# Causal attention, routed experts, second attention and FP4 gated feed-forward

A Trainium2 kernel in Tile, and a series of changes to it. Each change is traced through the code, then its result is given.

The kernel keeps each block's activations in `xs[b]`, runs a causal attention over groups of heads, routes every row to two experts through the DRAM tiles `x_rows` and `y_rows`, runs a second attention, and ends with a gated feed-forward on FP4-style block-scaled values. Matrix products run on TensorE into PSUM pools, while VectorE, ScalarE and GPSIMD do normalisation, softmax, gating and copies. In the first attention the dictionaries `soon`, `later` and `last_of` attach prologue, gate and send steps to numbered loop steps, so side work is interleaved with the scores in program order. Tile derives semaphores and slot waits from that program order. `in_order` and `Lane` add `NoSync` edges that keep a queue in code order, strictly for `dve`, `act` and `pool` in the first layer.

## The inputs

The reference program's inputs, by name, type and shape:

~~~text
L0_attn_hidden_states: float32 [16, 512, 128]
L0_attn_w_attn: float32 [384, 128]
L0_attn_b_attn: float32 [384]
L0_attn_w_proj: float32 [128, 128]
L0_attn_b_proj: float32 [128]
L0_ffn_Wg: float32 [128, 8]
L0_ffn_bg: float32 [8]
L0_ffn_W1: float32 [8, 128, 512]
L0_ffn_b1: float32 [8, 512]
L0_ffn_W2: float32 [8, 512, 128]
L0_ffn_b2: float32 [8, 128]
L1_attn_w_Q: float32 [128, 128]
L1_attn_w_K: float32 [128, 128]
L1_attn_w_V: float32 [128, 128]
L1_ffn_w_gate: float32 [352, 128]
L1_ffn_w_up: float32 [352, 128]
L1_ffn_w_down: float32 [128, 352]
~~~

## The kernel

This version passes the check below. Parts that the changes do not touch are left out, as marked.

~~~python
import math
from contextlib import ExitStack
import concourse.bass as bass
import concourse.tile as tile
from concourse import mybir
from concourse._compat import with_exitstack
F32 = mybir.dt.float32
BF16 = mybir.dt.bfloat16
I32 = mybir.dt.int32
F32R = mybir.dt.float32r
AF = mybir.ActivationFunctionType
ALU = mybir.AluOpType
AX = mybir.AxisListType
PSUM = bass.MemoryType.PSUM
P = 128
H = 16
D = 8
NI = 4
NS = 4
BLOCK = 16
EPS = 1e-5
MASKED = -float(2**30)
C_ID, C_MQ, C_MK, C_HM, C_ONE, C_REV, C_END = 0, 128, 256, 384, 388, 392, 400
def spare_row(i):
    return D * ((i + 1) % NI)
# ... lines 26 to 49 left out
):
    nc = tc.nc
    B, S, E = x_in.shape
    NC = S // P
    NE, _, DFF = w1.shape
    NF = DFF // P
    TS = 512
    CAP = B * S + TS
    NT = 2 * B * S // TS + NE - 1
    ROW = E + 3
    I = w_gate.shape[0]
    SCALE = float(D) ** -0.5
    cp = ctx.enter_context(tc.tile_pool(name="const", bufs=1))
    cst = cp.tile([P, C_END], F32, name="cst")
# ... lines 64 to 66 left out
    xs = [cp.tile([P, NC, E], F32, name=f"x{b}") for b in range(B)]
    def fetch(b):
        return nc.sync.dma_start(out=xs[b], in_=x_in[b].rearrange("(c p) e -> p c e", p=P))
    fetch(0)
    wqkv_sb = cp.tile([E, 3 * E], F32, name="wqkv_sb")
    nc.scalar.dma_start(out=wqkv_sb, in_=wqkv)
    bqk_sb = cp.tile([E, 2], F32, name="bqk_sb")
    nc.scalar.dma_start(out=bqk_sb, in_=bqk)
    bv_sb = cp.tile([E, 1], F32, name="bv_sb")
    nc.scalar.dma_start(out=bv_sb, in_=bv.rearrange("o e -> e o"))
    wproj_sb = cp.tile([E, E], F32, name="wproj_sb")
    nc.scalar.dma_start(out=wproj_sb, in_=wproj)
    bproj_sb = cp.tile([1, E], F32, name="bproj_sb")
    nc.scalar.dma_start(out=bproj_sb, in_=bproj)
    wg_sb = cp.tile([E, NE], F32, name="wg_sb")
    nc.gpsimd.dma_start(out=wg_sb, in_=wg)
    bg_bc = cp.tile([P, 1, NE], F32, name="bg_bc")
    nc.gpsimd.dma_start(out=bg_bc[:, 0, :], in_=bg.partition_broadcast(P))
    w1q_sb = cp.tile([E, 3 * E], F32, name="w1q_sb")
    for j, w in enumerate((wq1, wk1, wv1)):
        nc.gpsimd.dma_start(out=w1q_sb[:, j * E : (j + 1) * E], in_=w)
    IC = 4
    IP = I // IC
    cuts = [(i, min(P, I - i)) for i in range(0, I, P)]
    wgT = cp.tile([E, I], F32, name="wgT")
    wuT = cp.tile([E, I], F32, name="wuT")
    wdT = cp.tile([P, len(cuts), E], F32, name="wdT")
    ident_bf = cp.tile([P, P], BF16, name="ident_bf")
    nc.vector.tensor_copy(ident_bf, ident)
    mask_bf = cp.tile([P, 2, P], BF16, name="mask_bf")
# ... lines 97 to 99 left out
    mhalf = cp.tile([P, NC], F32, name="mhalf")
    nc.gpsimd.memset(mhalf, -0.5)
    ones = cp.tile([1, P], F32, name="ones")
    nc.gpsimd.memset(ones, 1.0)
    route = ctx.enter_context(tc.tile_pool(name="route", bufs=1, space=bass.MemoryType.DRAM))
    x_rows = route.tile([NE * CAP + TS, ROW], F32, name="x_rows")
    y_rows = route.tile([NT * TS, E], F32, name="y_rows")
    slots = cp.tile([P, B, 2, NC], I32, name="slots")
    backs = cp.tile([P, B, 2, NC], I32, name="backs")
    tri = cp.tile([P, 3, P], BF16, name="tri")
# ... lines 110 to 113 left out
    first = cp.tile([P, NE], F32, name="first")
# ... lines 115 to 117 left out
    free = cp.tile([P, NE], F32, name="free")
    nc.vector.tensor_copy(free, first)
    last = {}
    def in_order(ins, queue="pe", passing=False):
        if queue in last:
            tc.add_manual_dep(
                ins.ins, last[queue].name,
                mybir.DependencyInfo(
                    mybir.DependencyClass.NoSync, mybir.DependencyReason.DATA
                ),
                reason="in_order",
            )
        if not passing:
            last[queue] = ins.ins
        return ins
    class Lane:
        def __init__(self, engine, queue):
            self.engine, self.queue = engine, queue
        def __getattr__(self, name):
            f = getattr(self.engine, name)
            def call(*args, **kw):
                ins = f(*args, **kw)
                if self.queue in strict or self.queue in passing:
                    in_order(ins, self.queue, passing=self.queue not in strict)
                return ins
# ... lines 143 to 146 left out
    def layernorm_steps(pool, b, xn=None):
        xb = xs[b]
        st = {}
        def stats():
            t = pool.tile([P, NC, 6], F32, tag="ln_st", name="ln_st")
            for c in range(NC):
                vec.bn_stats(t[:, c, :], xb[:, c, :])
            st["t"] = t
        def moments():
            mv = pool.tile([P, NC, 2], F32, tag="ln_mv", name="ln_mv")
            for c in range(NC):
                vec.bn_aggr(mv[:, c, :], st["t"][:, c, :])
            ve = pool.tile([P, NC], F32, tag="ln_ve", name="ln_ve")
            vec.tensor_scalar(ve, mv[:, :, 1], EPS, None, ALU.add)
            rstd = pool.tile([P, NC], F32, tag="ln_rstd", name="ln_rstd")
            in_order(nc.gpsimd.tensor_tensor(rstd, ve, mhalf, ALU.pow), queue="pool")
            st["mv"], st["rstd"], st["ve"] = mv, rstd, ve
        def spread_of(tag):
            std = pool.tile([P, NC], F32, tag=tag, name=tag)
            in_order(nc.gpsimd.tensor_tensor(std, st["ve"], st["rstd"], ALU.mult), queue="pool")
            st["std"] = std
        def negate():
            nm = pool.tile([P, NC], F32, tag="ln_nm", name="ln_nm")
            vec.tensor_scalar(nm, st["mv"][:, :, 0], -1.0, None, ALU.mult)
            st["nm"] = nm
        def apply_all():
            to = pool.tile([P, NC, E], F32, tag="xn", name="xn")
# ... lines 174 to 179 left out
        def shift():
            nm = pool.tile([P, NC], F32, tag="ln_nm", name="ln_nm")
            vec.scalar_tensor_tensor(
                nm, st["mv"][:, :, 0], -1.0, st["rstd"], ALU.mult, ALU.mult
            )
            st["nm"] = nm
        def apply(part):
            if part == 0:
                st["to"] = (
                    pool.tile([P, NC, E], F32, tag="xn", name="xn") if xn is None else xn()
# ... lines 190 to 201 left out
    def layernorm(pool, b, xn=None, by_act=False, by=None, turns=False):
        xb = xs[b]
        st = pool.tile([P, NC, 6], F32, tag="ln_st", name="ln_st")
        mv = pool.tile([P, NC, 2], F32, tag="ln_mv", name="ln_mv")
# ... lines 206 to 211 left out
        ve = pool.tile([P, NC], F32, tag="ln_ve", name="ln_ve")
        nc.vector.tensor_scalar(ve, mv[:, :, 1], EPS, None, ALU.add)
        rstd = pool.tile([P, NC], F32, tag="ln_rstd", name="ln_rstd")
        in_order(nc.gpsimd.tensor_tensor(rstd, ve, mhalf, ALU.pow), queue="pool")
        nm = pool.tile([P, NC], F32, tag="ln_nm", name="ln_nm")
        nc.vector.tensor_scalar(nm, mv[:, :, 0], -1.0, None, ALU.mult)
        if xn is None:
            xn = pool.tile([P, NC, E], F32, tag="xn", name="xn")
# ... lines 220 to 238 left out
        return xn
    def mm(out, lhsT, rhs, start=True, stop=True):
        return in_order(nc.tensor.matmul(out, lhsT, rhs, start=start, stop=stop))
    def turn_to(out, src):
        return in_order(nc.tensor.transpose(out, src, ident))
    def transposed(pool, psum, src, tag, copy):
# ... lines 245 to 247 left out
        dst = pool.tile([P, S], F32, tag=tag, name=tag)
        copy(dst, ps)
        return dst
    def table(name, shape, dtype=F32):
        return cp.tile(shape, dtype, name=name)
# ... lines 253 to 256 left out
    NK = B * S // TS
    marks = table("marks", [P, 1, NK])
    nc.vector.tensor_scalar(marks, stepf[:, :, 0:NK], float(TS), None, ALU.mult)
    held = table("held", [P, NE, 1])
    over = table("over", [P, NE, NK + 1])
    nc.vector.memset(over, 0.0)
    owned = table("owned", [P, NE, 1])
    level = table("level", [P, NK, 1])
    ends = table("ends", [P, 2, NK])
    kth = table("kth", [P, NT, 1])
    spot = table("spot", [P, NT, 1])
    who = table("who", [P, NT, 1])
    code = table("code", [P, NT])
    row = table("row", [P, NT])
    plan = table("plan", [1, 2, NT], I32)
    zeros = table("zeros", [P, 1, ROW])
    nc.vector.memset(zeros, 0.0)
    def rows_of(t, at):
        return t[at, :].rearrange("(k p) e -> p k e", p=P)
    def summed(pair, n, at):
        u, d = 0, 1
        while d < n:
            vec.tensor_copy(at(1 - u, 0, d), at(u, 0, d))
            vec.tensor_tensor(at(1 - u, d, n), at(u, d, n), at(u, 0, n - d), ALU.add)
            u, d = 1 - u, 2 * d
        return u
    def plan_tiles(pool):
        past = pool.tile([P, NT, NK], BF16, name="past", bufs=1)
        has = pool.tile([P, 2, NT, NE], BF16, name="has", bufs=1)
        vec.tensor_tensor(held[:, :, 0], free, first, ALU.subtract)
        vec.tensor_tensor(
            over[:, :, 0:NK], held.to_broadcast([P, NE, NK]), marks.to_broadcast([P, NE, NK]),
            ALU.is_gt,
        )
        vec.tensor_reduce(owned, over, AX.X, ALU.add)
        vec.tensor_reduce(
            level, over[:, :, 0:NK].rearrange("p e k -> p k e"), AX.X, ALU.add
        )
        vec.tensor_copy(ends[:, 0, :], level[:, :, 0])
        u = summed(ends, NK, lambda u, i, j: ends[:, u, i:j])
        sofar = ends[:, u, :]
        wide = [P, NT, NK]
        stept = stepf.rearrange("p o t -> p t o")
        vec.tensor_tensor(
            past, stept.to_broadcast(wide), sofar.unsqueeze(1).to_broadcast(wide), ALU.is_ge
        )
        vec.tensor_reduce(kth, past, AX.X, ALU.add)
        vec.tensor_tensor(
            past, past, level.rearrange("p k o -> p o k").to_broadcast(wide), ALU.mult
        )
        vec.tensor_reduce(spot, past, AX.X, ALU.add)
        vec.tensor_tensor(spot, stept, spot, ALU.subtract)
        wide = [P, NT, NE]
        vec.tensor_tensor(
            has[:, 0], owned.rearrange("p e o -> p o e").to_broadcast(wide),
            kth.to_broadcast(wide), ALU.is_gt,
        )
        v = summed(has, NE, lambda u, i, j: has[:, u, :, i:j])
        vec.tensor_tensor(has[:, v], has[:, v], spot.to_broadcast(wide), ALU.is_le)
        vec.tensor_reduce(who, has[:, v], AX.X, ALU.add)
        vec.tensor_scalar(code, who[:, :, 0], -1.0, float(NE), ALU.mult, ALU.add)
        vec.tensor_tensor(
            has[:, 1 - v], rev.to_broadcast(wide), code.unsqueeze(2).to_broadcast(wide),
            ALU.is_equal,
        )
        mine = pool.tile(wide, F32, name="mine", tag="pt", bufs=12)
        vec.tensor_tensor(
            mine, has[:, 1 - v], held.rearrange("p e o -> p o e").to_broadcast(wide), ALU.mult
        )
        vec.tensor_reduce(spot, mine, AX.X, ALU.add)
        vec.tensor_scalar(spot, spot, -float(TS), 0.0, ALU.add, ALU.max)
        vec.tensor_scalar(kth, kth, float(TS), None, ALU.mult)
        vec.tensor_tensor(row, kth[:, :, 0], spot[:, :, 0], ALU.min)
        vec.scalar_tensor_tensor(row, who[:, :, 0], float(CAP), row, ALU.mult, ALU.add)
        vec.tensor_copy(plan[:, 0, :], row[0:1, :])
        vec.tensor_scalar(who, who, float(NE - 1), None, ALU.min)
        vec.tensor_copy(plan[:, 1, :], who[0:1, :, 0])
    def clear(e):
        in_order(nc.sync.dma_start(
            out=rows_of(x_rows, slice(e * CAP, e * CAP + TS)),
            in_=zeros.to_broadcast([P, TS // P, ROW]),
        ), queue="sp", passing=True)
    MAGIC, STEP = 1.5 * 2.0**22, 2.0**22 - 4
    def gate_steps(pool, for_dve, b0, NG, bias_gate):
        M = NG * NC
        st = {}
        def small(tag, n=NE, dtype=F32):
            t = pool.tile([P, 2 * NC, n], dtype, tag=tag, name=tag, bufs=1)
            return t[:, 0:M, :]
        def bc(t):
            return t.to_broadcast([P, M, NE])
        revs = rev.to_broadcast([P, M, NE])
        def rows_tile(u):
            st[u] = pool.tile([P, NC, ROW], F32, tag="xg", name="xg", bufs=3)
            return st[u]
        def norm(u):
            return layernorm_steps(pool, b0 + u, lambda: rows_tile(u))
        def logits(u, lane, rstd, raw):
            if u == 0:
                st["lg"] = small("g_lg")
            lg = st["lg"][:, u * NC : (u + 1) * NC, :]
            lane.tensor_tensor(lg, raw, bias_gate.to_broadcast([P, NC, NE]), ALU.add)
            lane.tensor_tensor(lg, lg, rstd.unsqueeze(2).to_broadcast([P, NC, NE]), ALU.mult)
            lane.tensor_tensor(lg, lg, bg_bc.to_broadcast([P, NC, NE]), ALU.add)
        def marked(p, k):
            m = small(f"g_m{k}", 1)
# ... lines 363 to 367 left out
        def placed(k):
            r = small(f"g_r{k}", 1)
            vec.tensor_reduce(r, st["eq"], AX.X, ALU.max)
            oh = small(f"g_oh{k}")
            vec.tensor_tensor(oh, revs, bc(r), ALU.is_equal)
            st["r", k], st["o", k] = r, oh
        def first_of_two():
            marked(st["lg"], 1)
            placed(1)
        def second_of_two():
            lg = st["lg"]
            vec.scalar_tensor_tensor(lg, st["o", 1], MASKED, lg, ALU.mult, ALU.add)
            marked(lg, 2)
        def second_placed():
            placed(2)
# ... lines 383 to 402 left out
        def taken():
            p3 = st["p3"]
            pos = small("g_eq")
            vec.tensor_tensor(pos, p3[:, 0:M, :], free.unsqueeze(1).to_broadcast([P, M, NE]), ALU.add)
            vec.tensor_tensor(free, pos[:, M - 1, :], p3[:, M, :], ALU.add)
            st["pos"] = pos
# ... lines 409 to 446 left out
    def fp4_steps(pool, b):
# ... lines 448 to 450 left out
        def blocks(t):
            return t.rearrange("p c (n k) -> p (c n) k", k=BLOCK)
        def moments():
            steps["moments"]()
            steps["negate"]()
        def largest():
            st["mx"] = pool.tile([P, S // BLOCK, 1], F32, tag="q_mx", name="q_mx")
            vec.tensor_reduce(
                st["mx"], blocks(ln["to"]), AX.X, ALU.max, apply_absolute_value=True
            )
        def scale():
            vec.tensor_scalar(scales[b], st["mx"], 1.0 / 6.0, 1e-12, ALU.mult, ALU.max)
        def inverse():
            rc = pool.tile([P, S // BLOCK, 1], F32, tag="q_rc", name="q_rc")
            vec.reciprocal(rc, scales[b])
            vec.tensor_scalar(rc, rc, 1.0 - 2.0**-23, None, ALU.mult)
            st["rc"] = rc
        def scaled():
            v = ln["to"]
            in_order(nc.gpsimd.tensor_tensor(
                blocks(v), blocks(v), st["rc"].to_broadcast(wide), ALU.mult
            ), queue="pool")
        def size():
            st["a"] = pool.tile([P, NC, E], F32, tag="q_a", name="q_a", bufs=1)
            act.activation(st["a"], ln["to"], AF.Abs, scale=STEP)
        def size_at_least():
            in_order(
                nc.gpsimd.tensor_scalar(st["a"], st["a"], MAGIC, None, ALU.max), queue="pool"
            )
        def to_grid(dst):
            in_order(
                nc.gpsimd.tensor_tensor(dst, st["a"], ln["to"], ALU.subtract), queue="pool"
            )
        return dict(
            stats=steps["stats"], moments=moments, apply=steps["apply_all"], largest=largest,
            scale=scale, inverse=inverse, scaled=scaled, size=size,
            least=size_at_least, down=lambda: to_grid(ln["to"]), grid=lambda: to_grid(grids[b]),
        )
    SM, SM_STEP = 4, 32
    def attention(layer):
        causal = layer == 0
        orders = ("dve", "act", "pool")
        if causal:
            strict.update(orders)
        else:
            strict.clear()
            passing.add("dve")
        w_sb = wqkv_sb if causal else w1q_sb
        actx = ExitStack()
        front = actx.enter_context(tc.tile_pool(name=f"attn{layer}", bufs=2))
        pool = front
        keep = actx.enter_context(tc.tile_pool(name=f"keep{layer}", bufs=1))
        dram = actx.enter_context(
            tc.tile_pool(name=f"dram{layer}", bufs=2, space=bass.MemoryType.DRAM)
        )
        ps_s = actx.enter_context(tc.tile_pool(name=f"ps_s{layer}", bufs=2, space=PSUM))
        ring = {}
        def own_ring():
            ps_c = actx.enter_context(tc.tile_pool(name=f"ps_c{layer}", bufs=4, space=PSUM))
            ring["act"] = lambda name: ps_c.tile([P, S], F32, tag="c", name=name)
        if causal:
            own_ring()
        NP = 8
        NHF = 4
        NQK = 4
        def for_dve(name):
            return ps_s.tile([P, 2, S], F32, tag="s", name=name)
        def for_act(name):
            return ring["act"](name)
        wp = keep.tile([E, 2, E], F32, name="wp")
        def weights_turned():
            for t in range(2):
                vec.tensor_copy(
                    wp[:, t, :].rearrange("e (j d p) -> e j d p", j=2, d=D),
                    w_sb[:, t * E : (t + 1) * E].rearrange("e (j p d) -> e j d p", j=2, d=D),
                )
        if causal:
            bp = keep.tile([E, 2], F32, name="bp")
# ... lines 529 to 533 left out
            bv_bc = keep.tile([E, P], F32, name="bv_bc")
            b_bc = keep.tile([P, 1, E], F32, name="b_bc")
            EG = E + NE
            wv = keep.tile([E, EG], F32, name="wv")
            wo = keep.tile([E, EG], F32, name="wo")
            bias_gate = keep.tile([P, 1, NE], F32, name="bias_gate")
            def turned_square(src, name):
                ps = for_dve("ps_w")[:, 0, 0:P]
                turn_to(ps, src)
                t = front.tile([P, S], F32, tag="av_sb", name=name)[:, 0:P]
                vec.tensor_copy(t, ps)
                return t
            def gate_weights():
                mean = front.tile([P, S], F32, tag="av_sb", name="mean")[:, 0:P]
                vec.memset(mean, 1.0 / E)
                ps = for_dve("ps_w")[:, 0, 0:NE]
                mm(ps, mean, wg_sb)
                vec.tensor_tensor(wv[:, E:EG], wg_sb, ps, ALU.subtract)
                vec.tensor_copy(wv[:, 0:E], w_sb[:, 2 * E : 3 * E])
            def projection_weights():
                vec.tensor_copy(bv_bc, bv_sb.to_broadcast([E, P]))
                ps = for_dve("ps_b")[:, 0, 0:P]
                mm(ps, bv_bc, wproj_sb, stop=False)
                mm(ps, ones, bproj_sb, start=False)
                vec.tensor_copy(b_bc[:, 0, :], ps)
                vec.tensor_copy(wo[:, 0:E], wproj_sb)
                for lhs, to in (
                    (turned_square(wproj_sb, "wprojT"), wo[:, E:EG]),
                    (turned_square(b_bc[:, 0, :], "b_T"), bias_gate[:, 0, :]),
                ):
                    ps = for_dve("ps_w")[:, 0, 0:NE]
                    mm(ps, lhs, wv[:, E:EG])
                    vec.tensor_copy(to, ps)
        pat = keep.tile([P, 1], F32, name="pat")
        def pattern():
            vec.tensor_reduce(pat, ident[:, SM::SM_STEP], AX.X, ALU.add)
            vec.tensor_scalar(pat, pat, -1.0, None, ALU.mult)
        zrow = dram.tile([4, 1, NC, P], F32, name="zrow", tag="zrow", bufs=1)
# ... lines 572 to 575 left out
        def strips(n, by_pool=False):
            q = keep.tile([P, NHF, S], F32R, name=f"q{n}")
            in_order(nc.gpsimd.memset(q.bitcast(F32), 0.0), queue="pool")
            k = keep.tile([P, NHF, S], F32R, name=f"k{n}")
            to, fill = k.rearrange("p n s -> p (n s)"), pat.to_broadcast([P, NHF * S])
            if by_pool:
                in_order(nc.gpsimd.tensor_copy(to, fill), queue="pool")
            else:
                vec.tensor_copy(to, fill)
            qs.append(q)
            ks.append(k)
        def value_columns(n):
            va = keep.tile([P, NC, H, 32], F32, name=f"va{n}")
            in_order(nc.gpsimd.memset(va, 0.0), queue="pool")
            in_order(nc.gpsimd.memset(va[:, :, :, D : D + 1], 1.0), queue="pool")
            vas.append(va)
        NV = 3 if causal else 2
# ... lines 593 to 595 left out
        def prologue(b):
            st = {}
            def norm():
                st["xn"] = layernorm(front, b, turns=True)
            def turn():
                st["xnT"] = transposed(front, for_act, st["xn"], "xnT", act.copy)
            def split(t):
# ... lines 603 to 609 left out
                hi = front.tile([P, S], F32R, tag="hi", name=f"hi{t}")
                lo = front.tile([P, S], F32R, tag="lo", name=f"lo{t}")
# ... lines 612 to 614 left out
                full = front.tile([P, S], F32, tag="full", name=f"full{t}", bufs=1)
# ... lines 616 to 622 left out
            def high(t):
                ps, hi, lo = st["split", t]
                act.activation(hi, ps, AF.Identity, bias=bp[:, t : t + 1])
# ... lines 626 to 631 left out
            def parted(t):
                parts = []
                for u, part in enumerate(st["split", t][1:]):
                    d = dram.tile([P, S], F32, tag=f"d{t}{u}", name=f"d{t}{u}")
# ... lines 636 to 638 left out
            def spread(hf, only=None):
# ... lines 640 to 654 left out
                mx = front.tile([P, NC, 2, NHF], F32, tag="mx", name="mx", bufs=3)
                halves[b, hf] = dict(q=qs[n], k=ks[n], mx=mx)
            def values():
# ... lines 658 to 679 left out
                raw = front.tile([P, NC, NE], F32, tag="raw", name="raw", bufs=4)
# ... lines 681 to 687 left out
            if causal:
                steps, ln = layernorm_steps(front, b)
                def moments():
                    steps["moments"]()
                    steps["spread_of"]("ln_sd")
                    steps["negate"]()
                def turn_it():
                    st["xn"] = ln["to"]
                    turn()
                def biased():
                    in_order(nc.gpsimd.tensor_tensor(
                        xs[b], xs[b], b_bc.to_broadcast([P, NC, E]), ALU.add
                    ), queue="pool")
                def first_moments():
                    steps["moments"]()
                    steps["shift"]()
# ... lines 704 to 712 left out
            def moments_of():
                steps["moments"]()
                steps["negate"]()
            def turn_of():
                st["xn"] = ln["to"]
                turn()
# ... lines 719 to 725 left out
        def strip(j):
            return slice(64 * j, 64 * (j + 1))
# ... lines 728 to 749 left out
        def part_max(b, hf):
            hv = halves[b, hf]
            ml = front.tile([P, NC, 2, 2, NHF], F32R, tag="ml", name="ml")
# ... lines 753 to 757 left out
        def put_max(b, hf):
# ... lines 759 to 762 left out
            R = 4 * NHF
            for c in range(NC):
                turn_to(ps[0:R, c * P : (c + 1) * P], flat[:, c, :])
            mT = front.tile([R, S], F32R, tag="mT", name="mT")
# ... lines 767 to 771 left out
        def main_parts(b, g):
# ... lines 773 to 776 left out
            def score(kc, pairs):
# ... lines 778 to 789 left out
                for j, ps in enumerate(tiles):
                    pt = pool.tile([P, S], F32, tag="pt", name="pt", bufs=12 if causal else 8)
# ... lines 792 to 817 left out
            def leave():
                t = pool.tile([P, S], F32, tag="av_sb", name="av_sb")
                act.copy(t, acc.pop(0))
                return t
            return score, attend, leave
        def divide(b, g, t):
            st = state[b]
            if g == 0:
                st["at"] = pool.tile([P, NC, E], F32, tag="at", name="at")
# ... lines 827 to 831 left out
            rec = pool.tile([P, NC * 4, 1], F32, tag="rec", name="rec")
# ... lines 833 to 840 left out
        def turn_back(b):
            if causal:
                state[b]["aT"] = transposed(pool, for_act, state[b]["at"], "aT", act.copy)
# ... lines 844 to 864 left out
        LEAD = 3
        G = 4
        groups = [(b, g) for b in range(B) for g in range(G)]
        def parts(blocks):
            return [(0, 1)] if causal and 2 * blocks * P <= S else [(0,), (1,)]
        def max_steps(n):
            if n >= len(groups):
                return []
            b, g = groups[n]
            return [
                [(lambda c=c, u=u: row_max(b, g, c, u)) for u in parts(c + 1)]
                for c in reversed(range(NC))
            ]
        def max_done(n, step=None):
            if n < len(groups) and n % 2 == 1:
                at = groups[n][0], (n % G) // 2
                if step is None:
                    part_max(*at)
                    put_max(*at)
                else:
                    soon.setdefault(step, []).append(lambda: part_max(*at))
                    later.setdefault(step + (not causal), []).append(lambda: put_max(*at))
        soon, later, last_of = {}, {}, {}
        pro = {}
        if causal:
            pro = {b: prologue(b) for b in range(3)}
            def run(b, *names):
                for name in names:
                    pro[b][name]()
            run(0, "stats", "first_moments")
            fetch(1)
            weights_turned()
            run(0, "apply0", "apply1", "turn", "both")
            pattern()
            strips(0)
            run(1, "stats", "first_moments")
            run(0, "low", "first")
            strips(1)
            run(0, "second")
            run(1, "apply0", "apply1", "turn", "both")
            run(1, "low")
            value_columns(0)
            run(0, "spread")
            strips(2)
            run(1, "first")
            def behind_first():
                gate_weights()
                run(0, "values")
                value_columns(1)
                run(1, "spread", "values")
                strips(3)
                run(1, "second")
                projection_weights()
                run(0, "biased")
                run(1, "biased")
                in_order(fetch(2), queue="sp")
            for b in range(3, B):
                at = max(NC * G * (b - 2) - 20, 0)
                later.setdefault(at, []).append(lambda b=b: fetch(b))
            for e in range(NE + 1):
                later.setdefault(6 + 2 * e, []).append(lambda e=e: clear(e))
            for n in range(LEAD):
                for fs in max_steps(n):
                    for f in fs:
                        f()
                if n == 0:
                    behind_first()
                if n == 2:
                    value_columns(2)
                    run(2, "stats", "moments")
                max_done(n)
            for b in range(2, B):
                if b not in pro:
                    pro[b] = prologue(b)
                T = NC * G * (b - 2)
                for name, at, when in (
                    ("stats", -13, later), ("moments", -9, later), ("apply", 2, later),
                    ("biased", 3, later), ("turn", 6, later), ("values", 7, later),
                    ("both", 10, last_of), ("low", 11, later), ("first", 13, later),
                    ("second", 16, later),
                ):
                    if T + at >= 0:
                        when.setdefault(T + at, []).append(pro[b][name])
        else:
            for b in range(2, B):
                T = NC * G * (b - 2)
# ... lines 951 to 962 left out
            def between(i, part, f):
                def run(misc):
                    ring["act"] = misc
                    f()
                hooks.setdefault((i, part), []).append(run)
# ... lines 968 to 977 left out
            for n in range(2):
                between(1 + n, 2, lambda n=n: strips(n))
            between(4, 2, lambda: value_columns(0))
            start(0, NE - 1)
            between(NE + 5, 0, pro[0]["values"])
            between(NE + 5, 2, pro[0]["second"])
            rows = [f for n in range(LEAD) for fs in max_steps(n) for f in fs]
            for m, f in enumerate(rows):
                between(NE + 6 + m // 3, m % 3, f)
            m = 2 * len(rows) // 3
            between(NE + 6 + m // 3, m % 3, lambda: max_done(1))
            start(1, 2 * NE - 1)
# ... lines 990 to 994 left out
            pool = actx.enter_context(tc.tile_pool(name="scores", bufs=2))
            keep = actx.enter_context(tc.tile_pool(name="keep", bufs=1))
            own_ring()
            for step, f in (
                (0, lambda: strips(2, True)), (1, pro[1]["first"]), (2, lambda: strips(3, True)),
                (3, pro[1]["second"]), (3, lambda: value_columns(1)), (6, pro[1]["values"]),
            ):
                later.setdefault(step, []).append(f)
        behind, left = [], []
        gate = {}
        def gate_after(b, step):
            ng = 2 if b < B - 4 else 1
            u = b % ng
            if u == 0:
                gate[0] = gate_steps(pool, for_dve, b, ng, bias_gate)
            f = gate[0]
            norm, ln = f["norm"](u)
            lane = gps if b < B - 2 else vec
            if ng == 2:
                steps = (
                    (1, 1), (2, 1), (3, 1), (4, 1), (9, 1), (10, 1), (9, 1), (10, 1), (11, 1),
                    (12, 1), (13, 1), (14, 0), (16, 1), (18, 1), (20, 1), (21, 1), (21, 1),
                )
            elif b < B - 2:
                steps = (
                    (1, 1), (2, 1), (3, 1), (4, 1), (9, 1), (10, 1), (6, 1), (7, 1), (8, 1),
                    (9, 1), (10, 1), (11, 0), (13, 1), (11, 1), (12, 1), (14, 1),
                )
            else:
                steps = (
                    (1, 1), (1, 1), (3, 1), (3, 1), (3, 2), (3, 2), (3, 2), (4, 1), (4, 1),
                    (4, 2), (5, 1), (6, 0), (5, 2), (6, 1), (6, 1), (5, 2),
                )
            todo = [
                norm["stats"], norm["moments"],
                lambda: f["logits"](u, lane, ln["rstd"], raws.pop(b)),
                norm["shift"], norm["apply0"], norm["apply1"],
            ]
            if u == ng - 1:
                todo += [
                    f["first_of_two"], f["second_of_two"], f["second_placed"], f["both"],
                    f["place"], f["taken"], f["shares"], lambda: f["slot"](1),
                    lambda: f["slot"](2),
                ]
                todo += [lambda v=v: f["fill"](v) for v in range(ng)]
            todo = list(zip(steps, todo))
            if u == ng - 1:
                d = max(steps)[0]
                rows = [(v, k, c) for v in range(ng) for k in range(2) for c in range(NC)]
                for m, r in enumerate(rows):
                    at = d + 1 + m
                    if b == B - 4:
                        at = 22 + m
                    elif b == B - 3:
                        at = 14 + m
                    todo.append(((at, 1), lambda r=r: f["send"](*r)))
                if b == B - 1:
                    todo.append(((d, 2), lambda: plan_tiles(pool)))
            whens = soon, later, last_of
            for (d, w), run in todo:
                whens[w].setdefault(step + d, []).append(run)
        def quantize_after(b, step):
            f = fp4_steps(front, b)
            if b == B - 1:
                return
            if b == B - 2:
                for name, d in zip(f, (2, 3, 4, 5, 5, 6, 7, 8, 9, 9, 10)):
                    later.setdefault(step + d, []).append(f[name])
                return
            for name, d in (
# ... lines 1065 to 1067 left out
            ):
                later.setdefault(step + d, []).append(f[name])
        maxima = []
        def first_maxima(now):
# ... lines 1072 to 1135 left out
    def quantized(pool, src, parts, n, dst, width=None, bufs=None):
        nb = n // BLOCK
        width = width or n
        def blocks(t):
            return t.rearrange("p (n k) -> p n k", k=BLOCK)
        def tmp(tag):
            t = pool.tile([P, width], F32, tag=f"{tag}{width}", name=f"{tag}{n}", bufs=bufs)
            return t[0:parts, 0:n]
        def small(tag):
            t = pool.tile([P, nb, 1], F32, tag=f"{tag}{n}", name=f"{tag}{n}")
            return t[0:parts]
        mx = small("q_mx")
        nc.vector.tensor_reduce(mx, blocks(src), AX.X, ALU.max, apply_absolute_value=True)
        sc = small("q_sc")
        nc.vector.tensor_scalar(sc, mx, 1.0 / 6.0, 1e-12, ALU.mult, ALU.max)
        rc = small("q_rc")
        nc.vector.reciprocal(rc, sc)
        nc.vector.tensor_scalar(rc, rc, 1.0 - 2.0**-23, None, ALU.mult)
        wide = [parts, nb, BLOCK]
        v = tmp("q_v")
        nc.gpsimd.tensor_tensor(blocks(v), blocks(src), rc.to_broadcast(wide), ALU.mult)
        a = tmp("q_r")
        nc.scalar.activation(a, v, AF.Abs, scale=STEP)
        t = tmp("q_t")
        nc.vector.scalar_tensor_tensor(t, a, MAGIC, v, ALU.max, ALU.subtract)
        nc.vector.scalar_tensor_tensor(t, a, MAGIC, t, ALU.max, ALU.subtract)
        nc.gpsimd.tensor_tensor(blocks(dst), blocks(t), sc.to_broadcast(wide), ALU.mult)
    def places_back(pool, b):
        NB = NK + 1
        if "back" not in tables:
            t = pool.tile([P, 2, NE, NB], F32, name="tile_at", bufs=1)
            vec.tensor_copy(t[:, 0], over)
            v = summed(t, NE, lambda u, i, j: t[:, u, i:j, :])
            t, o = t[:, v], t[:, 1 - v]
            vec.tensor_tensor(t, t, over, ALU.subtract)
            u = (NK - 1).bit_length() % 2
            vec.memset(o, 0.0)
            vec.tensor_tensor(
                o[:, :, 0:NK], ends[:, u, :].unsqueeze(1).to_broadcast([P, NE, NK]),
                level.rearrange("p k o -> p o k").to_broadcast([P, NE, NK]), ALU.subtract,
            )
            vec.tensor_tensor(t, t, o, ALU.add)
            number = pool.tile([P, NE, NB], I32, name="number", bufs=1)
            nc.gpsimd.iota(number, pattern=[[NB, NE], [1, NB]], base=0, channel_multiplier=0)
            nf = pool.tile([P, NE, NB], F32, name="nf", bufs=1)
            vec.tensor_copy(nf, number)
            vec.tensor_tensor(t, t, nf, ALU.subtract)
            vec.tensor_scalar(t, t, float(TS), None, ALU.mult)
            vec.tensor_scalar(held, held, -float(TS), 0.0, ALU.add, ALU.max)
            o = o[:, :, 0:NK]
            wide = [P, NE, NK]
            vec.tensor_tensor(
                o, marks.to_broadcast(wide), held.to_broadcast(wide), ALU.subtract
            )
            vec.scalar_tensor_tensor(
                t[:, :, 0:NK], o, 0.0, t[:, :, 0:NK], ALU.max, ALU.add
            )
            tables["back"] = t, nf
        t, nf = (x.rearrange("p e k -> p (e k)").unsqueeze(1) for x in tables["back"])
        few = [P, 2 * NC, 1]
        wide = [P, 2 * NC, NE * NB]
        own = slots[:, b].rearrange("p k c -> p (k c)").unsqueeze(2)
        q = pool.tile(few, I32, tag="pb_q", name="pb_q", bufs=1)
        vec.tensor_scalar(q, own, TS.bit_length() - 1, None, ALU.logical_shift_right)
        qf = pool.tile(few, F32, tag="pb_f", name="pb_f", bufs=1)
        vec.tensor_copy(qf, q)
        hit = pool.tile(wide, F32, tag="pb_hit", name="pb_hit", bufs=1)
        vec.tensor_tensor(hit, nf.to_broadcast(wide), qf.to_broadcast(wide), ALU.is_equal)
        vec.tensor_tensor(hit, hit, t.to_broadcast(wide), ALU.mult)
        vec.tensor_reduce(qf, hit, AX.X, ALU.add)
        at = pool.tile(few, F32, tag="pb_at", name="pb_at", bufs=1)
# ... lines 1207 to 1210 left out
    def collect_steps(pool, b, k):
        st = {}
        def gather():
            got = pool.tile([P, NC, E], F32, tag="got", name="got")
# ... lines 1215 to 1223 left out
        def add():
            in_order(nc.gpsimd.tensor_tensor(xs[b], xs[b], st["got"], ALU.add), queue="pool")
        return gather, add
    def collect(pool, b):
        for k in range(2):
            for f in collect_steps(pool, b, k):
                f()
    def moe(hooks):
        ectx = ExitStack()
        pool = ectx.enter_context(tc.tile_pool(name="moe", bufs=2))
        ps_h = ectx.enter_context(tc.tile_pool(name="ps_h", bufs=2, space=PSUM))
        ps_y = ectx.enter_context(tc.tile_pool(name="ps_y", bufs=1, space=PSUM))
        ps_m = ectx.enter_context(tc.tile_pool(name="ps_me", bufs=1, space=PSUM))
        def misc(name):
            return ps_m.tile([P, S], F32, tag="m", name=name)
        tiles = {}
        def load(i):
# ... lines 1241 to 1244 left out
            xt = pool.tile([P, TS // P, ROW], F32, tag="xt", name="xt", bufs=4)
            nc.sync.dma_start(out=xt, in_=rows_of(x_rows, bass.ds(at, TS)))
            w1t = pool.tile([E, DFF], F32, tag="w1t", name="w1t", bufs=4)
            nc.sync.dma_start(out=w1t, in_=w1[bass.ds(e, 1)].rearrange("o e f -> e (o f)"))
            w2t = pool.tile([P, NF, E], F32, tag="w2t", name="w2t", bufs=4)
# ... lines 1250 to 1252 left out
            b1t = pool.tile([P, NF], F32, tag="b1t", name="b1t", bufs=4)
# ... lines 1254 to 1259 left out
            b2t = pool.tile([P, 1, E], F32, tag="b2t", name="b2t", bufs=4)
# ... lines 1261 to 1264 left out
        def enter(i):
# ... lines 1266 to 1268 left out
            w = pool.tile([P, TS // P, 1], F32, tag="wt", name="wt", bufs=3)
# ... lines 1270 to 1275 left out
        def hidden(i):
            t = tiles[i]
            h = pool.tile([P, NF, TS], F32, tag="h", name="h")
            for f in range(NF):
                ps = ps_h.tile([P, TS], F32, tag="h", name="ps_h")
# ... lines 1281 to 1283 left out
        def project(i):
            t = tiles.pop(i)
            ps = ps_y.tile([P, TS // P, E], F32, tag="y", name="ps_y")
# ... lines 1287 to 1292 left out
            y = pool.tile([P, TS // P, E], F32, tag="yt", name="yt")
# ... lines 1294 to 1299 left out
        def ffn_weights():
            parts_ = {}
            def lead(name, w):
                raw = pool.tile([IP, IC, E], F32, tag="raw_w", name="raw_w", bufs=1)
                nc.sync.dma_start(out=raw, in_=w.rearrange("(c p) e -> p c e", p=IP))
                q = pool.tile([P, IC * E], F32, tag="q_w", name="q_w", bufs=1)
# ... lines 1306 to 1321 left out
            def trail():
                raw = pool.tile([E, I], F32, tag="raw_w", name="raw_d", bufs=1)
                nc.sync.dma_start(out=raw, in_=w_down)
                q = pool.tile([P, IC * E], F32, tag="q_w", name="q_d", bufs=1)[:, 0:I]
# ... lines 1326 to 1339 left out
        def hook(i, part):
            for f in hooks.get((i, part), []):
                f(misc)
# ... lines 1343 to 1363 left out
    def gated_ffn():
        fctx = ExitStack()
        pool = fctx.enter_context(tc.tile_pool(name="ffn", bufs=2))
        ps_g = fctx.enter_context(tc.tile_pool(name="ps_gu", bufs=2, space=PSUM))
        ps_m = fctx.enter_context(tc.tile_pool(name="ps_mf", bufs=3, space=PSUM))
        ps_o = fctx.enter_context(tc.tile_pool(name="ps_of", bufs=1, space=PSUM))
        NB = I // BLOCK
        U = NC // 2
        def misc(name):
            return ps_m.tile([P, S], F32, tag="m", name=name)
        def blocks(t):
            return t.rearrange("p c (n k) -> p (c n) k", k=BLOCK)
        st = {b: {} for b in range(B)}
        def wide_of(b, name):
            return st[b][name].rearrange("p c n -> p (c n)").unsqueeze(2).to_broadcast(
                [P, NC * NB, BLOCK]
            )
        def scaled_back(b):
            xq = pool.tile([P, NC, E], F32, tag="xq", name="xq")
# ... lines 1383 to 1387 left out
        def turn(b):
            st[b]["xqT"] = transposed(pool, misc, st[b].pop("xq"), "xqT", act.copy)
        def up(b, c):
            if c == 0:
                st[b]["h"] = pool.tile([P, NC, I], F32, tag="hid", name="hid", bufs=4)
            cols = slice(c * P, (c + 1) * P)
            ps = ps_g.tile([P, 2, 512], F32, tag="gu", name="ps_gu")
# ... lines 1395 to 1400 left out
        def largest(b, u):
            if u == 0:
                for name in ("mx", "sc", "rc"):
                    st[b][name] = pool.tile([P, NC, NB], F32, tag=f"f_{name}", name=f"f_{name}")
# ... lines 1405 to 1409 left out
        def scaled(b):
            mx, sc, rc, h = (st[b][name] for name in ("mx", "sc", "rc", "h"))
            vec.tensor_scalar(sc, mx, 1.0 / 6.0, 1e-12, ALU.mult, ALU.max)
            vec.reciprocal(rc, sc)
            vec.tensor_scalar(rc, rc, 1.0 - 2.0**-23, None, ALU.mult)
            vec.tensor_tensor(blocks(h), blocks(h), wide_of(b, "rc"), ALU.mult)
        def size(b):
            st[b]["a"] = pool.tile([P, NC, I], F32, tag="f_a", name="f_a")
            act.activation(st[b]["a"], st[b]["h"], AF.Abs, scale=STEP)
        def to_grid(b):
            h = st[b]["h"]
            for u in range(2):
                vec.scalar_tensor_tensor(h, st[b]["a"], MAGIC, h, ALU.max, ALU.subtract)
        def back(b):
            h = st[b]["h"]
            gps.tensor_tensor(blocks(h), blocks(h), wide_of(b, "sc"), ALU.mult)
        def hidden_turned(b, j):
            if j == 0:
                st[b]["hT"] = pool.tile([P, len(cuts), S], F32, tag="hT", name="hT")
# ... lines 1429 to 1433 left out
        def down(b):
            ps = ps_o.tile([P, S], F32, tag="o", name="ps_o")
# ... lines 1436 to 1443 left out
        def leave(b):
            xf = xs[b].rearrange("p c e -> p (c e)")
            vec.tensor_tensor(xf, xf, st.pop(b)["o"], ALU.add)
            nc.sync.dma_start(out=out[b].rearrange("(c p) e -> p c e", p=P), in_=xs[b])
# ... lines 1448 to 1485 left out
    later_pool = ctx.enter_context(tc.tile_pool(name="grids", bufs=1))
    grids = [later_pool.tile([P, NC, E], BF16, name=f"grid{b}") for b in range(B)]
    scales = [later_pool.tile([P, S // BLOCK, 1], F32, name=f"scale{b}") for b in range(B)]
# ... lines 1489 to 1502 left out
def kernel(**inputs):
# ... lines 1504 to 1508 left out
    E = x.shape[-1]
# ... lines 1510 to 1534 left out
    for name, a in host.items():
        a = np.ascontiguousarray(a)
        arrays[f"in_{name}_dram"] = a
        args.append(
            nc.dram_tensor(
# ... lines 1540 to 1542 left out
    args.append(nc.dram_tensor("out_0_dram", x.shape, F32, kind="ExternalOutput").ap())
# ... lines 1544 to 1548 left out
~~~

## The check

Each version is built for the chip and then run in the instruction-level simulator with its race detector on. The run must end, and the outputs must be finite and agree with the reference within bounds. A version can fail by a data race (a PSUM bank conflict among them), a semaphore race, a deadlock, NaN or inf, wrong values, a read of memory that it has not written, or a refusal by the build. The simulator fills memory that was never written with NaN and refuses most reads of bytes that still belong to an earlier tile. Tile gives a tile its slot at its first write; tiles of one tag take their slots in the order in which the code first writes them, while other ready work may be reordered; a deadlock over slots is found when the kernel is built.

## Change 1, to the kernel above

~~~diff
--- before.py
+++ after.py
@@ -332,10 +332,10 @@
         vec.tensor_scalar(who, who, float(NE - 1), None, ALU.min)
         vec.tensor_copy(plan[:, 1, :], who[0:1, :, 0])
     def clear(e):
-        in_order(nc.sync.dma_start(
+        nc.sync.dma_start(
             out=rows_of(x_rows, slice(e * CAP, e * CAP + TS)),
             in_=zeros.to_broadcast([P, TS // P, ROW]),
-        ), queue="sp", passing=True)
+        )
     MAGIC, STEP = 1.5 * 2.0**22, 2.0**22 - 4
     def gate_steps(pool, for_dve, b0, NG, bias_gate):
         M = NG * NC
@@ -494,7 +494,6 @@
             strict.update(orders)
         else:
             strict.clear()
-            passing.add("dve")
         w_sb = wqkv_sb if causal else w1q_sb
         actx = ExitStack()
         front = actx.enter_context(tc.tile_pool(name=f"attn{layer}", bufs=2))
~~~

The zero fills issued by `clear` lose their `in_order` edge on the `sp` queue, and the second attention no longer adds `dve` to `passing`. Two things are to be checked: whether every zero fill of `x_rows` lands before the `send` rows that share its range, and whether second-layer `vec` instructions, free to move ahead of first-layer ones, can take their slots without a cycle of waits.

`clear(e)` fills `TS` rows of `x_rows` and stays at step `6 + 2 * e`; the last is step 22 for the eight columns from `C_REV` to `C_END`. Sends of the first pair start 22 steps after block 1, whose last group alone begins at step `7 * NC`, so the code writes every fill first. The lost edge ran from `last["sp"]` to a fill. With `passing=True` the line `last[queue] = ins.ins` is skipped, so no send ever had an `in_order` edge from a fill. `x_rows` is a tile, so Tile tracks write after write and makes the later DMA wait for completion, which is the order between DMAs that the Trainium skill's DMA page tells an author to use. The first place holds.

With `strict` cleared, `passing.add("dve")` only added edges from the instruction in `last["dve"]` to later `vec` work. Second-layer tags live in pools such as `attn1` and `keep1`, and their first writes keep code order. The waits left are a subset of an acyclic set, and only work that is ready is moved ahead, so removing edges closes no circle. Data dependencies remain tracked.

Verdict: it passes the check.

Result: the version passed the check.

## Change 2, to the kernel above

~~~diff
--- before.py
+++ after.py
@@ -281,8 +281,8 @@
             u, d = 1 - u, 2 * d
         return u
     def plan_tiles(pool):
-        past = pool.tile([P, NT, NK], BF16, name="past", bufs=1)
-        has = pool.tile([P, 2, NT, NE], BF16, name="has", bufs=1)
+        past = pool.tile([P, NT, NK], BF16, name="past", tag="xg", bufs=3)
+        has = pool.tile([P, 2, NT, NE], BF16, name="has", tag="xg", bufs=3)
         vec.tensor_tensor(held[:, :, 0], free, first, ALU.subtract)
         vec.tensor_tensor(
             over[:, :, 0:NK], held.to_broadcast([P, NE, NK]), marks.to_broadcast([P, NE, NK]),
@@ -319,7 +319,7 @@
             has[:, 1 - v], rev.to_broadcast(wide), code.unsqueeze(2).to_broadcast(wide),
             ALU.is_equal,
         )
-        mine = pool.tile(wide, F32, name="mine", tag="pt", bufs=12)
+        mine = pool.tile(wide, F32, name="mine", tag="xg", bufs=3)
         vec.tensor_tensor(
             mine, has[:, 1 - v], held.rearrange("p e o -> p o e").to_broadcast(wide), ALU.mult
         )
~~~

In `plan_tiles` the tiles `past`, `has` and `mine` move to the tag `xg` with three buffers, leaving their own slots and the tag `pt`. Two things are to be checked: whether `past` and `has` keep their slots until their last reads, and whether each `xg` slot the three tiles need is released by `send` steps that do not wait on instructions ordered behind `plan_tiles`.

`plan_tiles(pool)` receives the pool of `gate_steps`, so its tiles join the ring of row tiles: blocks `B - 3`, `B - 2`, `B - 1`, then `past`, `has`, `mine`, over three slots. Block `B - 1` still needs its rows, since `plan_tiles` runs at step 6 and its sends start at 7. Two slots remain, for `past` and `has`. `past` is last read by `vec.tensor_reduce(spot, past, AX.X, ALU.add)`, ahead of `mine` on the strict `dve` queue, so `mine` takes that freed slot. `has` is last read by the instruction that first writes `mine` and keeps its own slot. Three slots cover the live tiles, and the first place holds.

Blocks are `NC * G`, or `4 * NC`, steps apart, but the gate steps of block `B - 1` start 5 steps earlier than that, at `NC * len(groups)`. Block `B - 2` issues its `2 * NC` sends at steps 7 to `6 + 2 * NC`, while `plan_tiles` falls at `4 * NC + 1` on the same clock. Block `B - 3` sends at 14 to `13 + 2 * NC`, against `8 * NC + 1`. These sends precede `plan_tiles` in the code, where data and order edges point only backwards, so the slots come free.

Verdict: it passes the check.

Result: the version passed the check.

## Change 3, to the kernel above

~~~diff
--- before.py
+++ after.py
@@ -904,7 +904,7 @@
             run(1, "apply0", "apply1", "turn", "both")
             run(1, "low")
             value_columns(0)
-            run(0, "spread")
+            run(0, "spread", "values")
             strips(2)
             run(1, "first")
             def behind_first():
~~~

The step `values` of block 0 is also run straight after `spread`, while its call inside `behind_first` stays. Two things are to be checked: whether `wv` is fully written in program order before the first `values` reads it, and whether a second run of `values` for block 0 leaves `raws`, the `raw` slots and `vas[0]` as their readers expect.

`wv` is a tile of `keep`, and the printed code writes it in `gate_weights`: `vec.tensor_tensor(wv[:, E:EG], wg_sb, ps, ALU.subtract)` and `vec.tensor_copy(wv[:, 0:E], w_sb[:, 2 * E : 3 * E])`. `gate_weights` is called from `behind_first`, and `behind_first` runs in the `LEAD` loop after the row maxima of `n == 0`. The new call `run(0, "spread", "values")` stands before `strips(2)`, ahead of that loop.

Tile builds dependencies from program order. At the first `values` no write of `wv` has been traced, so the read gets no producer to wait for. The later writes in `gate_weights` become write-after-read and wait for this read instead. The order is therefore fixed the wrong way round: `values` reads `wv` while its bytes have never been written.

The second run comes after `gate_weights`, asks for a further `raw` tile from four buffers, and would compute from the finished `wv`. It stands behind the bad read, so `raws`, `raw` and `vas[0]` do not decide. The simulator refuses the first read of `wv`.

Verdict: it reads memory that it has not written, or goes out of bounds.

Result: the version read memory that it had not written, or went out of bounds.

~~~text
RuntimeError: Attempt to read data for sbuf tensor wv_160 (id: 62) accessed memory that's uninitialized
~~~

## Change 4, to the kernel above

This one passes the check and is taken as given; a later change starts from it.

~~~diff
--- before.py
+++ after.py
@@ -900,24 +900,21 @@
             run(1, "stats", "first_moments")
             run(0, "low", "first")
             strips(1)
-            run(0, "second")
             run(1, "apply0", "apply1", "turn", "both")
+            value_columns(0)
+            gate_weights()
+            run(0, "spread", "values", "second")
             run(1, "low")
-            value_columns(0)
-            run(0, "spread")
             strips(2)
             run(1, "first")
-            def behind_first():
-                gate_weights()
-                run(0, "values")
-                value_columns(1)
-                run(1, "spread", "values")
-                strips(3)
-                run(1, "second")
-                projection_weights()
-                run(0, "biased")
-                run(1, "biased")
-                in_order(fetch(2), queue="sp")
+            value_columns(1)
+            run(1, "spread", "values")
+            strips(3)
+            run(1, "second")
+            projection_weights()
+            run(0, "biased")
+            run(1, "biased")
+            in_order(fetch(2), queue="sp")
             for b in range(3, B):
                 at = max(NC * G * (b - 2) - 20, 0)
                 later.setdefault(at, []).append(lambda b=b: fetch(b))
@@ -927,8 +924,6 @@
                 for fs in max_steps(n):
                     for f in fs:
                         f()
-                if n == 0:
-                    behind_first()
                 if n == 2:
                     value_columns(2)
                     run(2, "stats", "moments")
~~~

## Change 5, on top of change 4

~~~diff
--- before.py
+++ after.py
@@ -332,10 +332,10 @@
         vec.tensor_scalar(who, who, float(NE - 1), None, ALU.min)
         vec.tensor_copy(plan[:, 1, :], who[0:1, :, 0])
     def clear(e):
-        in_order(nc.sync.dma_start(
+        nc.sync.dma_start(
             out=rows_of(x_rows, slice(e * CAP, e * CAP + TS)),
             in_=zeros.to_broadcast([P, TS // P, ROW]),
-        ), queue="sp", passing=True)
+        )
     MAGIC, STEP = 1.5 * 2.0**22, 2.0**22 - 4
     def gate_steps(pool, for_dve, b0, NG, bias_gate):
         M = NG * NC
@@ -494,7 +494,6 @@
             strict.update(orders)
         else:
             strict.clear()
-            passing.add("dve")
         w_sb = wqkv_sb if causal else w1q_sb
         actx = ExitStack()
         front = actx.enter_context(tc.tile_pool(name=f"attn{layer}", bufs=2))
@@ -998,27 +997,22 @@
         behind, left = [], []
         gate = {}
         def gate_after(b, step):
-            ng = 2 if b < B - 4 else 1
+            ng = 2 if b < B - 2 else 1
             u = b % ng
             if u == 0:
                 gate[0] = gate_steps(pool, for_dve, b, ng, bias_gate)
             f = gate[0]
             norm, ln = f["norm"](u)
-            lane = gps if b < B - 2 else vec
+            lane = gps if ng == 2 else vec
             if ng == 2:
                 steps = (
                     (1, 1), (2, 1), (3, 1), (4, 1), (9, 1), (10, 1), (9, 1), (10, 1), (11, 1),
                     (12, 1), (13, 1), (14, 0), (16, 1), (18, 1), (20, 1), (21, 1), (21, 1),
                 )
-            elif b < B - 2:
-                steps = (
-                    (1, 1), (2, 1), (3, 1), (4, 1), (9, 1), (10, 1), (6, 1), (7, 1), (8, 1),
-                    (9, 1), (10, 1), (11, 0), (13, 1), (11, 1), (12, 1), (14, 1),
-                )
             else:
                 steps = (
-                    (1, 1), (1, 1), (3, 1), (3, 1), (3, 2), (3, 2), (3, 2), (4, 1), (4, 1),
-                    (4, 2), (5, 1), (6, 0), (5, 2), (6, 1), (6, 1), (5, 2),
+                    (1, 1), (1, 1), (3, 1), (3, 1), (3, 2), (4, 2), (6, 1), (7, 1), (8, 1),
+                    (8, 1), (9, 1), (10, 0), (9, 1), (10, 1), (10, 2), (9, 1),
                 )
             todo = [
                 norm["stats"], norm["moments"],
@@ -1169,7 +1163,7 @@
                 o[:, :, 0:NK], ends[:, u, :].unsqueeze(1).to_broadcast([P, NE, NK]),
                 level.rearrange("p k o -> p o k").to_broadcast([P, NE, NK]), ALU.subtract,
             )
-            vec.tensor_tensor(t, t, o, ALU.add)
+            nc.vector.tensor_tensor(t, t, o, ALU.add)
             number = pool.tile([P, NE, NB], I32, name="number", bufs=1)
             nc.gpsimd.iota(number, pattern=[[NB, NE], [1, NB]], base=0, channel_multiplier=0)
             nf = pool.tile([P, NE, NB], F32, name="nf", bufs=1)
~~~

Order edges on `clear`, the second layer's `vec` and one `places_back` add are dropped, and blocks `B - 4` and `B - 3` form a gate group of two, with the last blocks' steps rescheduled. Two things are to be checked: whether each single-buffer `g_` tile is last read before block `B - 2` rewrites its tag, and whether block `B - 3`'s `send` steps follow the `slot` and `fill` steps they read.

The pair ending at block `B - 3` writes `pos = small("g_eq")` at step 14 and has `slot(2)` at 20 and its fills at 21. Blocks are `NC * G` steps apart, 16 at `NC = 4`. Block `B - 2` now runs `first_of_two` at 6, which is 22 on the pair's clock, behind all of these. Its `logits` rewrite `g_lg` at 3, or 19, while the pair masks and marks `g_lg` in `second_of_two` at 10. The first place holds.

The pair's table places `slot(1)` at 18 and `slot(2)` at 20. The send loop still contains `elif b == B - 3:` with `at = 14 + m`, and block `B - 3` is now the end of a pair. The sends with `m` from 0 to 3 therefore run at steps 14 to 17, all before `slot(1)`.

`slots` is a `const` tile that the `slot` steps fill. A send traced before them has no earlier write of its columns to depend on, and the later write even waits for that read. The first send reads row numbers from `slots` that nothing has written; on a chip it would use whatever those bytes hold as row numbers.

Verdict: it reads memory that it has not written, or goes out of bounds.

Result: the version read memory that it had not written, or went out of bounds.

~~~text
RuntimeError: Attempt to read data for sbuf tensor slots_110 (id: 38) accessed memory that's uninitialized
~~~

## Change 6, to the kernel above

~~~diff
--- before.py
+++ after.py
@@ -1003,13 +1003,13 @@
         behind, left = [], []
         gate = {}
         def gate_after(b, step):
-            ng = 2 if b < B - 4 else 1
+            ng = 2 if b < B - 2 else 1
             u = b % ng
             if u == 0:
                 gate[0] = gate_steps(pool, for_dve, b, ng, bias_gate)
             f = gate[0]
             norm, ln = f["norm"](u)
-            lane = gps if b < B - 2 else vec
+            lane = gps if ng == 2 else vec
             if ng == 2:
                 steps = (
                     (1, 1), (2, 1), (3, 1), (4, 1), (9, 1), (10, 1), (9, 1), (10, 1), (11, 1),
~~~

Gate groups of two now extend to blocks `B - 4` and `B - 3`, which therefore take the two-block `steps` table. Two things are to be checked: whether block `B - 3`'s `send` steps come after the `slot` and `fill` steps whose results they read, and whether the pair's last reads of the single-buffer `g_` tiles come before block `B - 2`'s group writes those tags.

The pair now ends at block `B - 3`, with `slot(1)` at step 18, `slot(2)` at 20 and both fills at 21. The send loop keeps `elif b == B - 3:` with `at = 14 + m`, so the first sends come four steps before `slot(1)` writes `slots`. That place is broken, but it shows only when the kernel runs; the build meets another fault first.

`taken` writes `pos = small("g_eq")` at 14, with one buffer, and `st["pos"]` keeps it for the `slot` steps, through 20. Blocks are `NC * G` steps apart, at most 16: four `ps_c` tiles and two double `ps_s` tiles share 16 KiB per partition, so `S` is at most 512. Block `B - 2` runs `first_of_two` at 3, hence no later than 19 on the pair's clock.

There `marked` takes `g_eq` for the mask that `placed` reads as `st["eq"]`. Its vector write waits for the one slot, held by `pos`. That slot waits for `slot(2)`. `slot(2)` comes later in the code, and strict `dve` order holds its vector work behind the waiting write. The circle is closed.

Verdict: it deadlocks.

Result: the version deadlocked.

~~~text
DeadlockException: Deadlock detected!
Tile g_eq_11442 (needed by I-11443, InstTensorTensor from kernel.py::139) is waiting for a slot of tag 'g_eq' (without tag= or offset=, a tile's tag is its name) of pool 'attn0' (bufs=1); all of that tag's slots are held by g_eq_11218.
If the tiles on a line above must be live at the same time, raise bufs= for their tag or give some of them another tag.
  line 1544, in kernel: with tile.TileContext(nc) as tc:
~~~

## Change 7, to the kernel above

~~~diff
--- before.py
+++ after.py
@@ -904,12 +904,11 @@
             run(1, "apply0", "apply1", "turn", "both")
             run(1, "low")
             value_columns(0)
-            run(0, "spread")
+            run(0, "spread", "values")
             strips(2)
             run(1, "first")
             def behind_first():
                 gate_weights()
-                run(0, "values")
                 value_columns(1)
                 run(1, "spread", "values")
                 strips(3)
~~~

The step `values` of block 0 moves out of `behind_first` to directly after block 0's `spread`, before `strips(2)`. Two things are to be checked: whether the columns of `vas[0]` and the result of `spread` are written before `values` uses them, and whether `wv` is written by `gate_weights` in program order before `values` reads it.

`value_columns(0)` stands directly above the moved call. It creates `vas[0]`, clears it and sets column `D` to 1.0 with memsets on the strict `pool` queue. `run` calls its names in the order given, so `spread` is traced before `values`. Both precede `values` in program order, and Tile makes tracked readers wait for them. The first place holds.

For `wv` the order is different. The printed writes are the two `vec` instructions of `gate_weights`, one for `wv[:, E:EG]` and one for `wv[:, 0:E]`. That function is called first thing in `behind_first`, and `behind_first` is defined only below the moved call. It runs inside `for n in range(LEAD):`, after the row maxima of `n == 0`, so after the new `run(0, "spread", "values")`.

When `values` is traced, `wv` has no writer on record, so no wait is made for one. `gate_weights` then counts as a write after a read and is held behind `values`. Block 0's `values` thus reads a tile never written. On a chip it would use stale SBUF bytes as the value and gate weights.

Verdict: it reads memory that it has not written, or goes out of bounds.

Result: the version read memory that it had not written, or went out of bounds.

~~~text
RuntimeError: Attempt to read data for sbuf tensor wv_160 (id: 62) accessed memory that's uninitialized
~~~
